# A change to a kernel

A Trainium2 kernel in raw Bass. Each change is traced through the code before it is run; then its result is given, and at the end why.

## The inputs

From the reference program:

~~~python
kernel_name = 'mk_decoder_preln_d1_seqx_r2_47a5e5'
~~~

The reference program's inputs, by name, type and shape:

~~~text
x: float32 [8, 224, 512]
ctx_512: float32 [8, 750, 256]
L0_attn_W_in: float32 [512, 2048]
L0_attn_conv_w: float32 [1024, 4]
L0_attn_conv_b: float32 [1024]
L0_attn_W_x: float32 [1024, 96]
L0_attn_W_dt: float32 [64, 1024]
L0_attn_b_dt: float32 [1024]
L0_attn_A_log: float32 [1024, 16]
L0_attn_D: float32 [1024]
L0_attn_W_out: float32 [1024, 512]
L0_xattn_Wq: float32 [512, 512]
L0_xattn_bq: float32 [512]
L0_xattn_Wk: float32 [256, 512]
L0_xattn_bk: float32 [512]
L0_xattn_Wv: float32 [256, 512]
L0_xattn_bv: float32 [512]
L0_xattn_Wo: float32 [512, 512]
L0_xattn_bo: float32 [512]
L0_ffn_rW1: float32 [512, 1024]
L0_ffn_rb1: float32 [1024]
L0_ffn_rW2: float32 [1024, 4]
L0_ffn_rb2: float32 [4]
L0_ffn_We1: float32 [4, 512, 2048]
L0_ffn_be1: float32 [4, 2048]
L0_ffn_We2: float32 [4, 2048, 512]
L0_ffn_be2: float32 [4, 512]
~~~

## The kernel

This version passes the check below. Parts that the changes do not touch are left out, as marked.

~~~python
from contextlib import ExitStack
import concourse.bass as bass
from concourse import mybir
F32 = mybir.dt.float32
F32R = mybir.dt.float32r
I32 = mybir.dt.int32
U32 = mybir.dt.uint32
ALU = mybir.AluOpType
ACT = mybir.ActivationFunctionType
AX = mybir.AxisListType
P = 128
EPS = 1e-5
B, L, DM = 8, 224, 512
T = B * L
TT = 112
NT = T // TT
KC = DM // P
DI = 1024
CC = DI // P
TAPS = 4
R, NS = 64, 16
XR = R + 2 * NS
GB = 2
G = B // GB
GL = GB * L
# ... lines 26 to 28 left out
CTX, CD = 750, 256
CT = 125
NC = CTX // CT
CK = CD // P
HEADS, DK = 16, 32
HALF = CTX // 2
RH = 1024
RC = RH // P
E, H = 4, 2048
HC = H // P
# ... lines 39 to 42 left out
def mamba_in(nc, x, W_in, conv_w, conv_b, W_x, W_dt, b_dt, ident_in, xb_d, z_d, dt_d, u_d, bc_d, xs_d):
    ctx = ExitStack()
    sems = []
    with ctx:
        def sb(name, shape, dt=F32):
            return ctx.enter_context(nc.sbuf_tensor("a_" + name, shape, dt))
        def sem(name):
            sems.append(nc.alloc_semaphore(name="a_" + name))
            return sems[-1]
# ... lines 52 to 62 left out
        xb = sb("xb", [P, CC, T])
# ... lines 64 to 70 left out
        ps = ctx.enter_context(nc.psum_tensor("a_ps", [P, 8, 512], F32))
# ... lines 72 to 136 left out
        def _(dve):
# ... lines 138 to 173 left out
            for c in range(CC):
# ... lines 175 to 178 left out
                nc.vector.tensor_scalar(zs[:].rearrange("p (g t) -> p g t", g=G), ps[:, q:q + 4, 0:GL], bdt[:, c:c + 1],
                                        0.0, ALU.add, ALU.max).then_inc(relu_done, 1)
                dve.wait_ge(relu_done, c + 1)
                dve.wait_ge(ln_done, c + 1)
                nc.vector.tensor_tensor(acc[:, c % 2], acc[:, c % 2], zs[:], ALU.add).then_inc(dt_done, 1)
        @block.scalar
        def _(act):
            for s in (padded, z_done, silu_done):
                act.sem_inc(s, 1)
            act.wait_ge(var_done, 1)
            nc.scalar.activation(rstd[:], rstd[:], ACT.Sqrt).then_inc(std_done, 1)
            for i in range(NT):
                act.wait_ge(transposed, i + 1)
                nc.scalar.activation(xnT[:, :, i * TT:(i + 1) * TT],
                                     ps[:, i % 2, 0:KC * TT].rearrange("p (k t) -> p k t", k=KC),
                                     ACT.Copy).then_inc(xnT_done, 1)
            act.wait_ge(pad_zeroed, 1)
            act.wait_ge(loaded, 16 * (N_LOADS - 1))
            def evacuate(c):
                for g in range(G):
                    act.wait_ge(xb_mm, c + 1)
                    nc.scalar.activation(xpad[:, GB * g:GB * g + GB, TAPS - 1:],
                                         ps[:, g, 0:GL].rearrange("p (b t) -> p b t", b=GB),
                                         ACT.Copy).then_inc(padded, 1)
            def gates(c):
# ... lines 204 to 209 left out
                nc.scalar.activation(out, acc[:, 0], ACT.Silu,
                                     bias=cb[:, bass.ds(c, 1)]).then_inc(silu_done, 1)
# ... lines 212 to 214 left out
            for c in range(CC):
# ... lines 216 to 221 left out
                nc.scalar.activation(av, ps[:, q:q + 4, 0:GL], ACT.Abs, bias=bdt[:, c:c + 1]).then_inc(soft_step, 1)
                act.wait_ge(soft_step, 2 * c + 1)
                nc.scalar.activation(a, a, ACT.Exp, scale=-1.0).then_inc(soft_step, 1)
                act.wait_ge(soft_step, 2 * c + 2)
                nc.scalar.activation(a, a, ACT.Ln, bias=1.0).then_inc(ln_done, 1)
        @block.tensor
        def _(pe):
# ... lines 229 to 238 left out
            with pe.Fori(0, CC) as c:
                for half, done in ((0, xb_mm), (1, z_mm)):
                    pe.wait_ge(w_in_loaded[half], c * 16 + 16)
                    pe.wait_ge(padded if half == 0 else z_done, c * G + 1 if half == 0 else c + 1)
# ... lines 243 to 249 left out
            for g in range(G):
                for c in range(CC):
                    ins = nc.tensor.matmul(ps[0:XR, g, 0:GL], wx[:, c], xb[:, c, g * GL:(g + 1) * GL],
# ... lines 253 to 255 left out
            for c in range(CC):
                if c >= 2:
                    pe.wait_ge(dt_done, c - 1)
                for g in range(G):
                    ins = nc.tensor.matmul(ps[:, 4 * (c % 2) + g, 0:GL], wdt[:, c * P:(c + 1) * P],
                                           xdbl[0:R, g * GL:(g + 1) * GL], start=True, stop=True)
# ... lines 262 to 268 stand in the diff
            return ctx.enter_context(nc.sbuf_tensor("s_" + name, shape, dt))
        def sem(name):
            return ctx.enter_context(nc.semaphore("s_" + name))
        ident = sb("ident", [P, P])
        A = sb("A", [P, CC, NS])
        Dv = sb("D", [P, CC])
        Bc = sb("Bc", [P, NS, GL])
        Cc = sb("Cc", [P, 2, NS, GL])
        decay = sb("decay", [P, DBUF, HS, GL])
# ... lines 278 to 290 stand in the diff
        b_loaded = sem("b_loaded")
# ... lines 292 to 303 stand in the diff
        def batch(gg, pair, c):
            return gg * (2 * GB) + (GB * pair + c // 4)
        UNITS = 2 * CC
        def unit(gg, pair, n):
            return gg * (2 * UNITS) + (pair * UNITS + n)
        def chunk(gg, pair, n):
            return gg * (2 * CC) + (pair * CC + n)
        def cols(t, gg, pair):
            return t[:, bass.ds(gg * (2 * GL) + pair * GL, GL)]
# ... lines 313 to 315 left out
        def _(sp):
            sp.dma_start(ident[:], ident_in).then_inc(consts, 16)
            sp.dma_start(A[:], A_log.rearrange("(c p) n -> p c n", p=P)).then_inc(consts, 16)
            sp.dma_start(Dv[:], D).then_inc(consts, 16)
            sp.dma_start(wk[:], Wk.rearrange("(k p) n -> p k n", p=P)).then_inc(consts, 16)
            sp.dma_start(wv[:], Wv.rearrange("(k p) n -> p k n", p=P)).then_inc(consts, 16)
            sp.dma_start(bkc[:], bk).then_inc(consts, 16)
            with sp.Fori(0, G // 2) as gg:
                for pair in range(2):
                    for c in range(CC):
                        sp.wait_ge(decay_done, unit(gg, pair, 2 * c + 1))
                        sp.wait_ge(ub_done, unit(gg, pair, 2 * c + 1))
                        for j, src in enumerate((dt_d, u_d)):
                            sp.dma_start(early[:, c % 2, j], cols(src[c], gg, pair)).then_inc(early_loaded[c % 2], 16)
                        if c == 0:
                            sp.wait_ge(ub_done, unit(gg, pair, UB_FREE))
                            sp.dma_start(Bc[:], cols(bc_d[0:NS], gg, pair).partition_broadcast(P)).then_inc(b_loaded, 16)
                        if c % 4 == 0:
                            b = batch(gg, pair, c)
                            sp.wait_ge(kv_free, b + 1)
                            sp.dma_start(cxT[:], ctxT_in[bass.ds(b, 1)].rearrange("a (k p) t -> p (a k) t", p=P)).then_inc(ctx_loaded, 16)
        @block.gpsimd
        def _(pool):
            nc.gpsimd.sem_inc(ub_done, UB_FREE)
            with pool.Fori(0, G // 2) as gg:
                for pair in range(2):
                    for c in range(CC):
# ... lines 343 to 345 left out
                        for s in range(2):
                            pool.wait_ge(sum_done, unit(gg, pair, 2 * c + s + 1))
                            u = early[:, c % 2, 1].unsqueeze(1).to_broadcast([P, HS, GL])
                            nc.gpsimd.tensor_tensor(h[:, (2 * c + s) % HBUF], Bc[:, s * HS:(s + 1) * HS], u,
                                                    ALU.mult).then_inc(ub_done, 1)
# ... lines 351 to 357 stand in the diff
            act.wait_ge(a_step, 1)
            nc.scalar.activation(A[:], A[:], ACT.Copy, scale=-1.0).then_inc(a_done, 1)
# ... lines 360 to 381 stand in the diff
                    act.dma_start(Cc[:, pair], cols(bc_d[NS:], gg, pair).partition_broadcast(P)).then_inc(c_loaded[pair], 16)
                    for c in range(CC):
                        wait_slot(act, early_loaded, gg, pair, c, 2)
                        for s in range(2):
                            act.wait_ge(scan_done, unit(gg, pair, 2 * c + s + 1))
                            for n in range(HS):
                                ins = nc.scalar.activation(decay[:, s, n], early[:, c % 2, 0], ACT.Exp,
                                                           scale=A[:, c, s * HS + n:s * HS + n + 1])
# ... lines 390 to 404 stand in the diff
        def _(dve):
# ... lines 406 to 421 stand in the diff
                    for n in range(UNITS):
                        c, s, buf = n // 2, n % 2, n % HBUF
                        dve.wait_ge(decay_done, unit(gg, pair, n + 1 + UB_FREE))
# ... lines 425 to 429 left out
                        nc.vector.tensor_tensor_scan(hv, decay[:, s].rearrange("p n t -> p (n t)"), hv, 0.0,
                                                     ALU.mult, ALU.add).then_inc(scan_done, 1)
                        dve.wait_ge(scan_done, unit(gg, pair, n + 1 + DBUF))
                        if n == 0:
# ... lines 434 to 441 stand in the diff
            pe.sem_inc(sum_done, HBUF)
            pe.sem_inc(kv_free, 1)
            pe.wait_ge(consts, 96)
            with pe.Fori(0, G // 2) as gg:
                for pair in range(2):
# ... lines 447 to 456 stand in the diff
                            pe.wait_ge(v_done, b * NC + max(i, 1))
                            for k in range(CK):
                                ins = nc.tensor.matmul(vps[0:CT, i % 2], cxT[:, k, i * CT:(i + 1) * CT], wv[:, k],
                                                       start=(k == 0), stop=(k == CK - 1))
                            ins.then_inc(v_mm, 1)
                        if q == 3:
                            pe.wait_ge(v_mm, b * NC + NC)
                            pe.sem_inc(kv_free, 1)
                        pe.wait_ge(y1_done, chunk(gg, pair, c + 1))
                        for s in range(2):
                            pe.wait_ge(hc_done, unit(gg, pair, 2 * c + s + 2 + UNITS))
                            for n in range(HS):
# ... lines 469 to 477 stand in the diff
            return ctx.enter_context(nc.sbuf_tensor("t_" + name, shape, dt))
        def sem(name):
            return ctx.enter_context(nc.semaphore("t_" + name))
        ident = sb("ident", [P, P])
        wout, wq = sb("wout", [P, CC, DM]), sb("wq", [P, KC, DM])
        wo, rw1, rw2 = sb("wo", [P, KC, DM]), sb("rw1", [P, KC, RH]), sb("rw2", [P, RC, E])
        bqc, bvc, rb1c = sb("bqc", [P, KC]), sb("bvc", [P, KC]), sb("rb1c", [P, RC])
# ... lines 485 to 493 stand in the diff
        probs = sb("probs", [TT, 3, CTX])
        pT = sb("pT", [CT, 2, 4, NC, L])
        oT = sb("oT", [P, KC, L])
        rh = sb("rh", [P, RC, L])
        lg = sb("lg", [TT, 2, E])
        st, mv, rstd = sb("st", [TT, 4, 6]), sb("mv", [TT, 4, 2]), sb("rstd", [TT, 2, 2])
# ... lines 500 to 512 stand in the diff
        def wait(eng, name, n):
            eng.wait_ge(S[name], n + 1)
        block = ctx.enter_context(nc.Block())
        @block.sync
        def _(sp):
            start(sp, "w_out w_q w_rest g_loaded x_loaded x2_stored xn_stored lg_stored")
            def rows(w):
                return w.rearrange("(k p) n -> p k n", p=P)
            def loads(b, used):
                if used is not None:
                    wait(sp, "out_mm", used * 2)
                sp.dma_start(gT[:], y_d[:, :, bass.ds(b * L, L)].rearrange("c p t -> p c t")).then_inc(S["g_loaded"], 16)
                if used is not None:
# ... lines 526 to 534 stand in the diff
                             v_d[bass.ds(b, 1), :, :, j * P:(j + 1) * P].rearrange("a i p d -> p (a i) d")).then_inc(v_loaded[j], 16)
            def store(done, n, dst, src, stored):
                def of(b):
                    wait(sp, done, b * n + n)
                    sp.dma_start(dst[bass.ds(b, 1)].rearrange("a p u d -> p (a u) d"), src[:]).then_inc(S[stored], 16)
                return of
            store_x2 = store("x2_done", 2, x2_d, xr[1], "x2_stored")
            store_xn = store("xn2", 2, xn_d, xn[1], "xn_stored")
            store_logits = store("lg_done", 2, logits_d, lg, "lg_stored")
            sp.dma_start(ident[:], ident_in).then_inc(S["w_out"], 16)
            loads(0, None)
# ... lines 546 to 563 stand in the diff
            for stored in ("x2_stored", "xn_stored", "lg_stored"):
# ... lines 565 to 580 stand in the diff
                for u in range(2):
                    wait(dve, "x" + nth + "_done", b * 2 + u + 1)
                    nc.vector.bn_stats(st[:, 2 * w + u], xr[w][:, u]).then_inc(S["stat" + nth], 1)
                wait(dve, "stat" + nth, b * 2 + 2)
                dve.sem_inc(S["stat_seen"])
# ... lines 586 to 589 left out
                nc.vector.tensor_scalar(r, mv[:, 2 * w:2 * w + 2, 1], EPS, None, ALU.add).then_inc(S["var" + nth], 1)
# ... lines 591 to 593 left out
                wait(dve, "xn" + nth + "_mm", b * 2)
                if w == 1:
                    wait(dve, "xn_stored", b * 16)
# ... lines 597 to 605 stand in the diff
                nc.vector.reciprocal(rinv[:, n:n + 1], rsum[:, n:n + 1]).then_inc(S["rinv_done"], 1)
                wait(dve, "rinv_done", b * ITEMS + n + 1)
                nc.vector.tensor_scalar(probs[:, n % 3], probs[:, n % 3], rinv[:, n:n + 1], None,
                                        ALU.mult).then_inc(S["norm_done"], 1)
            def outputs(b, j):
                wait(dve, "pv_mm", b * KC + j + 1)
                nc.vector.tensor_scalar(oT[:, j], ps[:, 6 + j % 2, 0:L], bvc[:, j:j + 1], None, ALU.add).then_inc(S["o_done"], 1)
            def logits(b):
                for u in range(2):
                    wait(dve, "lg_stored", b * 16)
                    wait(dve, "lg_mm", b * 2 + u + 1)
                    nc.vector.tensor_tensor(lg[:, u], ps[0:TT, 6 + u, 0:E], rb2r[0:TT], ALU.add).then_inc(S["lg_done"], 1)
            def batch(b, first):
                wait(dve, "x_loaded", b * 16 + 16)
                wait(dve, "x2_done", b * 2)
                for u in range(2):
                    wait(dve, "out_mm", b * 2 + u + 1)
                    nc.vector.tensor_tensor(xr[0][:, u], ps[0:TT, 4 + u], xt[:, u], ALU.add).then_inc(S["x1_done"], 1)
                norm(b, 0)
                if not first:
# ... lines 626 to 641 stand in the diff
                wait(dve, "x2_stored", b * 16)
                for u in range(2):
                    wait(dve, "wo_mm", b * 2 + u + 1)
                    wait(dve, "x1b_done", b * 2 + u + 1)
# ... lines 646 to 652 stand in the diff
                batch(b, False)
            logits(B - 1)
        @block.scalar
        def _(act):
            start(act, "std1 std2 xn1T xn2T exp_done turn_done rh_done")
            def deviation(b, w):
                wait(act, f"var{w + 1}", b + 1)
                nc.scalar.activation(rstd[:, w], rstd[:, w], ACT.Sqrt).then_inc(S[f"std{w + 1}"], 1)
            def turned_norm(b, w):
                for u in range(2):
                    wait(act, f"xn{w + 1}_mm", b * 2 + u + 1)
                    nc.scalar.activation(xnT[w][:, :, u * TT:(u + 1) * TT],
                                         ps[:, 6 + u, 0:KC * TT].rearrange("p (k t) -> p k t", k=KC),
                                         ACT.Copy).then_inc(S[f"xn{w + 1}T"], 1)
            def router(b):
                turned_norm(b, 1)
                for c in range(RC):
                    wait(act, "rh_mm", b * RC + c + 1)
                    nc.scalar.activation(rh[:, c], ps[:, c % 4, 0:L], ACT.Gelu, bias=rb1c[:, c:c + 1]).then_inc(S["rh_done"], 1)
            def exponentials(b, n):
# ... lines 673 to 679 stand in the diff
                j = h // 4
                wait(act, "turn_mm", b * ITEMS + n + 1)
                wait(act, "pv_mm", b * KC + max(j - 1, 0))
                nc.scalar.activation(pT[:, j % 2, h % 4, :, u * TT:(u + 1) * TT].rearrange("p (a i) t -> p a i t", a=2),
                                     ps[0:CT, 4:6, 0:3 * TT].rearrange("p a (i t) -> p a i t", i=3),
                                     ACT.Copy).then_inc(S["turn_done"], 1)
            def batch(b, first):
                deviation(b, 0)
                if not first:
                    router(b - 1)
                turned_norm(b, 0)
                exponentials(b, 0)
                for n in range(ITEMS):
                    if n + 1 < ITEMS:
                        exponentials(b, n + 1)
                    turned_probs(b, n)
                deviation(b, 1)
            batch(0, True)
            wait(act, "w_rest", 16 * N_REST)
            with act.Fori(1, B) as b:
                batch(b, False)
            router(B - 1)
        @block.tensor
        def _(pe):
            start(pe, "out_mm xn1_mm xn2_mm q_mm score_mm turn_mm pv_mm wo_mm rh_mm lg_mm")
# ... lines 705 to 711 left out
            def router(b):
                wait(pe, "o_done", b * KC + KC)
                turn_norm(b, 1)
                wait(pe, "xn2T", b * 2 + 2)
                for c in range(RC):
                    wait(pe, "rh_done", b * RC + max(c - 3, 0))
                    for k in range(KC):
                        ins = nc.tensor.matmul(ps[:, c % 4, 0:L], rw1[:, k, c * P:(c + 1) * P], xnT[1][:, k],
                                               start=(k == 0), stop=(k == KC - 1))
                    ins.then_inc(S["rh_mm"], 1)
                wait(pe, "rh_done", b * RC + RC)
                for u in range(2):
                    for c in range(RC):
                        ins = nc.tensor.matmul(ps[0:TT, 6 + u, 0:E], rh[:, c, u * TT:(u + 1) * TT], rw2[:, c],
                                               start=(c == 0), stop=(c == RC - 1))
                    ins.then_inc(S["lg_mm"], 1)
# ... lines 728 to 738 stand in the diff
                wait(pe, "turn_done", b * ITEMS + n)
                for i in range(NC):
                    ins = nc.tensor.transpose(ps[0:CT, 4 + i // 3, (i % 3) * TT:(i % 3 + 1) * TT],
                                              probs[:, n % 3, i * CT:(i + 1) * CT], ident[0:TT, 0:TT])
                ins.then_inc(S["turn_mm"], 1)
            def values(b, j):
                pe.wait_ge(v_loaded[j], b * 16 + 16)
                wait(pe, "turn_done", b * ITEMS + 8 * j + 8)
                wait(pe, "o_done", b * KC + max(j - 1, 0))
                for i in range(NC):
# ... lines 749 to 754 left out
            def batch(b, first):
                wait(pe, "g_loaded", b * 16 + 16)
                wait(pe, "x2_done", b * 2)
                for u in range(2):
                    for c in range(CC):
                        ins = nc.tensor.matmul(ps[0:TT, 4 + u], gT[:, c, u * TT:(u + 1) * TT], wout[:, c],
                                               start=(c == 0), stop=(c == CC - 1))
                    ins.then_inc(S["out_mm"], 1)
                if first:
                    wait(pe, "w_q", 16 * N_Q)
                else:
                    router(b - 1)
                wait(pe, "lg_done", b * 2)
                turn_norm(b, 0)
                wait(pe, "xn1T", b * 2 + 2)
                for j in range(KC):
# ... lines 771 to 782 stand in the diff
                    if n + 2 < ITEMS:
                        scores(b, n + 2)
                    turn_probs(b, n)
                    if n >= 8 and n % 8 == 1:
                        values(b, n // 8 - 1)
                values(b, KC - 1)
                if first:
                    wait(pe, "w_rest", 16 * N_REST)
                wait(pe, "o_done", b * KC + KC)
                for u in range(2):
                    for j in range(KC):
                        ins = nc.tensor.matmul(ps[0:TT, 4 + u], oT[:, j, u * TT:(u + 1) * TT], wo[:, j],
                                               start=(j == 0), stop=(j == KC - 1))
                    ins.then_inc(S["wo_mm"], 1)
            wait(pe, "w_out", 16 * N_OUT)
# ... lines 798 to 801 left out
def experts(nc, We1, be1, We2, be2, upper_in, ident_in, tile_starts_in, x2_d, xn_d, logits_d, xs_d, out):
    ctx = ExitStack()
    PAIRS = [(a, b) for a in range(E) for b in range(a + 1, E)]
    WG = 4
# ... lines 806 to 810 left out
    with ctx:
        def sb(name, shape, dt=F32):
            return ctx.enter_context(nc.sbuf_tensor("e_" + name, shape, dt))
        def sem(name):
            return ctx.enter_context(nc.semaphore("e_" + name))
# ... lines 816 to 820 left out
        one = sb("one", [P, 1])
# ... lines 822 to 839 left out
        ps = ctx.enter_context(nc.psum_tensor("e_ps", [P, 8, 512], F32))
# ... lines 841 to 843 left out
        S = {n: sem(n) for n in (
            "consts lg_loaded step ones_set exped n_loaded rank_mm slots_done tiles_done n_scattered "
            "w_high w_split waited x_loaded x_mm x_high x_split h_mm h_done h_high h_split l2_mm y_done y_stored "
            "x2_loaded combined out_stored").split()}
        w_first = [sem(f"w_first{i}") for i in range(4)]
        w_loaded = [sem(f"w_loaded{i}") for i in range(4)]
        r_gathered = [sem(f"r_gathered{i}") for i in range(4)]
        FIRST = {n: 1 + HC for n in ("h_mm", "h_done", "h_high", "h_split", "l2_mm")}
        def start(eng, names):
            for name in names.split():
                eng.sem_inc(S[name], FIRST.get(name, 1))
        def wait(eng, name, n):
            eng.wait_ge(S[name], n + FIRST.get(name, 1))
# ... lines 857 to 862 left out
        def weights(eng, n):
            e, g, second = n // (2 * WG), n % (2 * WG) // 2, n % 2
            src = We2[e].rearrange("(g c p) n -> g p c n", p=P, g=WG)[g] if second else \
                We1[e].rearrange("(k p) n -> p k n", p=P)[:, :, g * GW:(g + 1) * GW]
            eng.dma_start(stage[:, n % 4], src).then_inc(w_first[n] if n < 4 else w_loaded[n % 4], 16)
# ... lines 868 to 957 left out
        def _(dve):
# ... lines 959 to 1035 left out
                        v.tensor_tensor(y[:, s], ps[:, Y_BANK + s], b2[:, e], ALU.add).then_inc(S["y_done"], 1)
                expert_tiles(dve, e, tokens, results)
            dve.wait_ge(S["x2_loaded"], 16 * 4)
            for i in range(NT):
                x2 = stage[0:TT, i // 4, i % 4]
                dve.wait_ge(r_gathered[i // 4], 16 * 2 * 4)
                for k in range(2):
                    v.scalar_tensor_tensor(out=x2, in0=back[k][:, i // 4, i % 4], scalar=gate[:, k, i:i + 1],
                                           in1=x2, op0=ALU.mult, op1=ALU.add).then_inc(S["combined"], 1)
# ... lines 1045 to 1047 left out
        def _(act):
            start(act, "exped x_high h_done y_stored")
            wait(act, "step", 2)
            nc.scalar.activation(p[:], p[:], ACT.Exp).then_inc(S["exped"], 1)
            for n in range(2 * WG):
                wait_weights(act, n)
                nc.scalar.activation(parts(n)[0], stage[:, n % 4], ACT.Copy).then_inc(S["w_high"], 1)
            wait(act, "consts", 16 * N_CONST)
            wait(act, "tiles_done", 1)
            for e in range(E):
                def tokens(t):
                    wait(act, "x_mm", t + 1)
                    for b in range(2):
                        nc.scalar.activation(xTh[:, 2 * b:2 * b + 2].rearrange("p k t -> p (k t)"), ps[:, X_BANK + b],
                                             ACT.Copy).then_inc(S["x_high"], 1)
                def hidden(i, n, t):
                    for c in range(HC):
                        wait(act, "h_mm", n * HC + c + 1)
                        wait(act, "h_split", n * HC + c - RING + 1)
                        nc.scalar.activation(h[:, c % RING], ps[:, H_BANK + c % RING, 0:GT], ACT.Gelu,
                                             bias=b1[:, e * HC + c:e * HC + c + 1]).then_inc(S["h_done"], 1)
                    tokens(t + 1)
                    wait(act, "y_done", 2 * n + 2)
                    act.dma_start(xs_v[bass.ds(i + e * EG, 1)].rearrange("a p h d -> (a p) h d"), y[:]).then_inc(S["y_stored"], 16)
# ... lines 1072 to 1076 left out
        def _(pe):
# ... lines 1078 to 1090 left out
            for e in range(E):
                def tokens(t):
                    pe.wait_ge(S["x_loaded"], 16 * t + 17)
# ... lines 1094 to 1099 left out
                def tile(i, n, t):
                    wait(pe, "x_split", 2 * t + 2)
                    for step in range(HC + AHEAD):
# ... lines 1103 to 1114 left out
                        if step >= AHEAD:
# ... lines 1116 to 1119 left out
                            if c == 0:
                                wait(pe, "y_done", 2 * n)
                            wait(pe, "h_split", n * HC + c + 1)
                            for s in range(HALVES):
                                rows = slice(s * P, s * P + P)
                                ins = products(ps[:, Y_BANK + s], (hh[:, k, rows], hl[:, k, rows]),
                                               (w2h[:, g, c % CW], w2l[:, g, c % CW]), c == 0, c == HC - 1)
                            ins.then_inc(S["l2_mm"], 1)
                expert_tiles(pe, e, tokens, tile)
def decoder(nc, a, out):
    def scratch(name, shape):
# ... lines 1131 to 1145 stand in the diff
_INS = ["x", "ctx_512"] + ["L0_attn_" + n for n in ("W_in", "conv_w", "conv_b", "W_x", "W_dt", "b_dt", "A_log", "D", "W_out")] \
    + ["L0_xattn_" + n for n in ("Wq", "bq", "Wk", "bk", "Wv", "bv", "Wo", "bo")] \
    + ["L0_ffn_" + n for n in ("rW1", "rb1", "rW2", "rb2", "We1", "be1", "We2", "be2")]
# ... lines 1149 to 1167 left out
~~~

## The check

Each version is built for the chip and then run in the instruction-level simulator with its race detector on. The run must end, and the outputs must be finite and agree with the reference within bounds. A version can fail by a data race, a semaphore race, a deadlock, NaN or inf, wrong values, a read of memory that it has not written, or a refusal by the build. The simulator fills memory that was never written with NaN and refuses most reads of bytes that still belong to an earlier tile.

## Change 1, to the kernel above

~~~diff
--- before.py
+++ after.py
@@ -262,7 +262,7 @@
                 ins.then_inc(dt_mm, 1)
     nc.clear_and_free_semaphores(sems)
     nc.all_engine_barrier()
-def state_space(nc, A_log, D, ident_in, xb_d, z_d, dt_d, u_d, bc_d, y_d, ctxT_in, Wk, bk, Wv, k_d, v_d):
+def state_space(nc, A_log, D, ident_in, xb_d, z_d, dt_d, u_d, bc_d, y_d, ctxT_in, Wk, bk, Wv, kh_d, kl_d, v_d):
     ctx = ExitStack()
     with ctx:
         def sb(name, shape, dt=F32):
@@ -278,13 +278,12 @@
         h = sb("h", [P, HBUF, HS, GL])
         early = sb("early", [P, 2, 2, GL])
         late = sb("late", [P, 2, 2, GL])
-        y1 = sb("y1", [P, GL])
-        y = sb("y", [P, GL])
         wk, wv, bkc = sb("wk", [P, CK, DM]), sb("wv", [P, CK, DM]), sb("bkc", [P, KC])
         cxT = sb("cxT", [P, CK, CTX])
-        kT, v = sb("kT", [P, CTX]), sb("v", [CT, 2, DM])
+        kh, kl = sb("kh", [P, CTX], F32R), sb("kl", [P, CTX], F32R)
+        v = sb("v", [CT, 2, DM])
         ps = ctx.enter_context(nc.psum_tensor("s_ps", [P, 2, 512], F32))
-        kps = ctx.enter_context(nc.psum_tensor("s_kps", [P, 2, 512], F32))
+        kps = ctx.enter_context(nc.psum_tensor("s_kps", [P, 2, 2, 512], F32))
         vps = ctx.enter_context(nc.psum_tensor("s_vps", [P, 2, 512], F32))
         consts = sem("consts")
         a_step, a_done = sem("a_step"), sem("a_done")
@@ -292,12 +291,12 @@
         c_loaded = [sem("c_loaded0"), sem("c_loaded1")]
         early_loaded = [sem("early_loaded0"), sem("early_loaded1")]
         late_loaded = [sem("late_loaded0"), sem("late_loaded1")]
-        y_stored = sem("y_stored")
+        y_stored = [sem("y_stored0"), sem("y_stored1")]
         edge_done = sem("edge_done")
         decay_done, ub_done, scan_done, hc_done, sum_done, y1_done, y_done = (
             sem(n) for n in ("decay_done", "ub_done", "scan_done", "hc_done", "sum_done", "y1_done", "y_done"))
-        ctx_loaded, kv_free, k_mm, v_mm, k_done, v_done, k_stored = (
-            sem(n) for n in ("ctx_loaded", "kv_free", "k_mm", "v_mm", "k_done", "v_done", "k_stored"))
+        ctx_loaded, kv_free, k_mm, v_mm, k_done, k_split, v_done, kh_stored, kl_stored = (
+            sem(n) for n in ("ctx_loaded", "kv_free", "k_mm", "v_mm", "k_done", "k_split", "v_done", "kh_stored", "kl_stored"))
         v_stored = [sem("v_stored0"), sem("v_stored1")]
         V_TILES = [(0, 1), (2, 3), (4,), (5,)]
         block = ctx.enter_context(nc.Block())
@@ -351,7 +350,7 @@
         @block.scalar
         def _(act):
             act.sem_inc(decay_done, UB_FREE)
-            for s in (y_stored, k_stored, *v_stored, k_done, v_done):
+            for s in (kh_stored, kl_stored, *v_stored, *y_stored, k_done, v_done):
                 act.sem_inc(s, 1)
             act.wait_ge(consts, 96)
             nc.scalar.activation(A[:], A[:], ACT.Exp).then_inc(a_step, 1)
@@ -360,22 +359,27 @@
             act.wait_ge(a_done, 1)
             def store(gg, pair, c):
                 act.wait_ge(y_done, chunk(gg, pair, c + 3))
-                act.dma_start(cols(y_d[c], gg, pair), y[:]).then_inc(y_stored, 16)
+                act.dma_start(cols(y_d[c], gg, pair), late[:, c % 2, 0]).then_inc(y_stored[c % 2], 16)
             def keys_values(gg, pair, c):
                 b, q = batch(gg, pair, c), c % 4
                 act.wait_ge(k_mm, b * KC + (q + 1))
-                act.wait_ge(k_stored, b * (16 * KC) + (16 * q + 1))
-                nc.scalar.activation(kT[:].rearrange("p (a c) -> p a c", a=2), kps[:, :, 0:HALF], ACT.Identity,
+                act.wait_ge(kh_stored, b * (16 * KC) + (16 * q + 1))
+                act.wait_ge(k_split, b * KC + (q + 2))
+                nc.scalar.activation(kh[:].rearrange("p (a c) -> p a c", a=2), kps[:, c % 2, :, 0:HALF], ACT.Identity,
                                      bias=bkc[:, q:q + 1]).then_inc(k_done, 1)
                 for i in V_TILES[q]:
                     act.wait_ge(v_mm, b * NC + (i + 1))
                     act.wait_ge(v_stored[i % 2], b * (16 * NC // 2) + (16 * (i // 2) + 1))
                     nc.scalar.activation(v[:, i % 2], vps[0:CT, i % 2], ACT.Copy).then_inc(v_done, 1)
                 act.wait_ge(k_done, b * KC + (q + 2))
-                act.dma_start(k_d[bass.ds(b, 1), q].rearrange("a p t -> (a p) t"), kT[:]).then_inc(k_stored, 16)
+                act.dma_start(kh_d[bass.ds(b, 1), q].rearrange("a p t -> (a p) t"), kh[:].bitcast(F32)).then_inc(kh_stored, 16)
                 for i in V_TILES[q]:
                     act.wait_ge(v_done, b * NC + (i + 2))
                     act.dma_start(v_d[bass.ds(b, 1), i].rearrange("a p d -> (a p) d"), v[:, i % 2]).then_inc(v_stored[i % 2], 16)
+            def store_low_keys(gg, pair, c):
+                b, q = batch(gg, pair, c), c % 4
+                act.wait_ge(k_split, b * KC + (q + 3))
+                act.dma_start(kl_d[bass.ds(b, 1), q].rearrange("a p t -> (a p) t"), kl[:].bitcast(F32)).then_inc(kl_stored, 16)
             with act.Fori(0, G // 2) as gg:
                 for pair in range(2):
                     act.wait_ge(hc_done, unit(gg, pair, 1))
@@ -390,15 +394,21 @@
                             ins.then_inc(decay_done, 1)
                             if s == 0 and c >= 1:
                                 keys_values(gg, pair, c - 1)
-                        act.wait_ge(y_done, chunk(gg, pair, c + 1))
+                            if s == 0 and c >= 2:
+                                store(gg, pair, c - 2)
+                                store_low_keys(gg, pair, c - 2)
+                        act.wait_ge(y_stored[c % 2], gg * (16 * CC) + (16 * (pair * CC // 2 + c // 2) + 1))
                         for j, src in enumerate((xb_d, z_d)):
                             act.dma_start(late[:, c % 2, j], cols(src[c], gg, pair)).then_inc(late_loaded[c % 2], 16)
-                        if c >= 1:
-                            store(gg, pair, c - 1)
+                    store_low_keys(gg, pair, CC - 2)
                     keys_values(gg, pair, CC - 1)
+                    store(gg, pair, CC - 2)
                     store(gg, pair, CC - 1)
-            act.wait_ge(y_stored, 16 * G * CC + 1)
-            act.wait_ge(k_stored, 16 * B * KC + 1)
+                    store_low_keys(gg, pair, CC - 1)
+            for s in y_stored:
+                act.wait_ge(s, 16 * G * CC // 2 + 1)
+            act.wait_ge(kh_stored, 16 * B * KC + 1)
+            act.wait_ge(kl_stored, 16 * B * KC + 1)
             for s in v_stored:
                 act.wait_ge(s, 16 * B * NC // 2 + 1)
         @block.vector
@@ -406,16 +416,23 @@
             def outputs(gg, pair, c):
                 wait_slot(dve, late_loaded, gg, pair, c, 2)
                 dve.wait_ge(sum_done, unit(gg, pair, 2 * c + 2 + HBUF))
-                dve.wait_ge(y_done, chunk(gg, pair, c + 2))
-                nc.vector.scalar_tensor_tensor(out=y1[:], in0=late[:, c % 2, 0], scalar=Dv[:, c:c + 1],
+                xb = late[:, c % 2, 0]
+                nc.vector.scalar_tensor_tensor(out=xb, in0=xb, scalar=Dv[:, c:c + 1],
                                                in1=ps[:, c % 2, 0:GL], op0=ALU.mult, op1=ALU.add).then_inc(y1_done, 1)
                 dve.wait_ge(y1_done, chunk(gg, pair, c + 3))
-                dve.wait_ge(y_stored, gg * (32 * CC) + (16 * (pair * CC + c) + 1))
-                nc.vector.tensor_tensor(y[:], y1[:], late[:, c % 2, 1], ALU.mult).then_inc(y_done, 1)
+                nc.vector.tensor_tensor(xb, xb, late[:, c % 2, 1], ALU.mult).then_inc(y_done, 1)
+            def low_keys(gg, pair, c):
+                b, q = batch(gg, pair, c), c % 4
+                dve.wait_ge(k_done, b * KC + (q + 2))
+                dve.wait_ge(kl_stored, b * (16 * KC) + (16 * q + 1))
+                nc.vector.scalar_tensor_tensor(out=kl[:].rearrange("p (a c) -> p a c", a=2), in0=kps[:, c % 2, :, 0:HALF],
+                                               scalar=bkc[:, q:q + 1], in1=kh[:].bitcast(F32).rearrange("p (a c) -> p a c", a=2),
+                                               op0=ALU.add, op1=ALU.subtract).then_inc(k_split, 1)
             dve.sem_inc(scan_done, DBUF)
             dve.sem_inc(hc_done, UNITS + 1)
             dve.sem_inc(y1_done, 2)
             dve.sem_inc(y_done, 2)
+            dve.sem_inc(k_split, 2)
             dve.wait_ge(consts, 96)
             with dve.Fori(0, G // 2) as gg:
                 for pair in range(2):
@@ -434,8 +451,10 @@
                             dve.wait_ge(c_loaded[pair], gg * 16 + 16)
                         nc.vector.tensor_tensor(h[:, buf], h[:, buf], Cc[:, pair, s * HS:(s + 1) * HS],
                                                 ALU.mult).then_inc(hc_done, 1)
-                        if s == 1 and c >= 1:
+                        if s == 0 and c >= 1:
                             outputs(gg, pair, c - 1)
+                        if s == 1:
+                            low_keys(gg, pair, c)
                     outputs(gg, pair, CC - 1)
         @block.tensor
         def _(pe):
@@ -447,10 +466,10 @@
                     for c in range(CC):
                         b, q = batch(gg, pair, c), c % 4
                         pe.wait_ge(ctx_loaded, b * 16 + 16)
-                        pe.wait_ge(k_done, b * KC + (q + 1))
+                        pe.wait_ge(k_split, b * KC + (q + 1))
                         for a in range(2):
                             for k in range(CK):
-                                ins = nc.tensor.matmul(kps[:, a, 0:HALF], wk[:, k, q * P:(q + 1) * P],
+                                ins = nc.tensor.matmul(kps[:, c % 2, a, 0:HALF], wk[:, k, q * P:(q + 1) * P],
                                                        cxT[:, k, a * HALF:(a + 1) * HALF], start=(k == 0), stop=(k == CK - 1))
                         ins.then_inc(k_mm, 1)
                         for i in V_TILES[q]:
@@ -469,9 +488,11 @@
                                 ins = nc.tensor.matmul(ps[:, c % 2, 0:GL], ident[:], h[:, (2 * c + s) % HBUF, n],
                                                        start=(s == 0 and n == 0), stop=(s == 1 and n == HS - 1))
                             ins.then_inc(sum_done, 1)
-def attention(nc, x, k_d, v_d, y_d, W_out, Wq, bq, bv, Wo, bo, rW1, rb1, rW2, rb2, ident_in,
+def attention(nc, x, kh_d, kl_d, v_d, y_d, W_out, Wq, bq, bv, Wo, bo, rW1, rb1, rW2, rb2, ident_in,
               x2_d, xn_d, logits_d):
     ctx = ExitStack()
+    PARTS = ((0, kh_d), (1, kl_d), (2, kh_d))
+    EVEN = HALF + 1
     ITEMS = 2 * HEADS
     with ctx:
         def sb(name, shape, dt=F32):
@@ -485,9 +506,10 @@
         bor, rb2r = sb("bor", [P, DM]), sb("rb2r", [P, E])
         gT = sb("gT", [P, CC, L])
         xt = sb("xt", [TT, 2, DM])
-        kT = sb("kT", [P, KC, CTX])
+        k3 = sb("k3", [3 * DK, 2, 4, CTX], F32R)
         v = sb("v", [CT, NC, DM])
-        qz = sb("qz", [P, HEADS, L])
+        q3 = sb("q3", [3 * DK, HEADS, L], F32R)
+        qf, qh, ql = sb("qf", [P, KC, L]), sb("qh", [P, L], F32R), sb("ql", [P, L], F32R)
         xr = [sb("x1", [TT, 2, DM]), sb("x2", [TT, 2, DM])]
         xn = [sb("xn1", [TT, 2, DM]), sb("xn2", [TT, 2, DM])]
         xnT = [sb("xnT1", [P, KC, L]), sb("xnT2", [P, KC, L])]
@@ -500,13 +522,16 @@
         nmax, rsum, rinv = sb("nmax", [TT, ITEMS]), sb("rsum", [TT, ITEMS]), sb("rinv", [TT, ITEMS])
         ps = ctx.enter_context(nc.psum_tensor("t_ps", [P, 8, 512], F32))
         S = {n: sem(n) for n in (
-            "w_out w_q w_rest g_loaded x_loaded q_zeroed out_mm x1_done x2_done stat1 stat2 stat_seen mv1 mv2 var1 var2 "
+            "w_out w_q w_rest g_loaded x_loaded out_mm x1_done x2_done stat1 stat2 stat_seen mv1 mv2 var1 var2 "
             "std1 std2 rstd1 rstd2 xn1 xn2 xn1_mm xn2_mm xn1T xn2T "
-            "q_mm q_done score_mm max_done exp_done rinv_done norm_done turn_mm turn_done "
+            "q_mm q_full q_high q_low q_low_seen q_done q_moved score_mm max_done exp_done rinv_done norm_done turn_mm turn_done "
             "pv_mm o_done wo_mm x1b_done x2_stored xn_stored rh_mm rh_done lg_mm lg_done lg_stored").split()}
         k_loaded = [sem(f"k_loaded{j}") for j in range(KC)]
         v_loaded = [sem(f"v_loaded{j}") for j in range(KC)]
         N_OUT, N_Q, N_REST = 2, 3, 6
+        def item_scores(n):
+            flat = ps[0:TT].rearrange("p b n -> p (b n)")
+            return flat[:, 1024 * (n % 2):1024 * (n % 2) + 2 * 513].rearrange("p (a n) -> p a n", a=2)[:, :, 0:HALF]
         def start(eng, names):
             for name in names.split():
                 eng.sem_inc(S[name], 1)
@@ -526,9 +551,11 @@
                     wait(sp, "x1_done", used * 2)
                 sp.dma_start(xt[:], x[bass.ds(b, 1)].rearrange("a (u p) d -> p (a u) d", p=TT)).then_inc(S["x_loaded"], 16)
             def load_heads(b, used, j):
-                if used is not None:
-                    wait(sp, "score_mm", used * ITEMS - (ITEMS - 8 * j - 8))
-                sp.dma_start(kT[:, j], k_d[bass.ds(b, 1), j].rearrange("a p t -> (a p) t")).then_inc(k_loaded[j], 16)
+                if used is not None or j >= 2:
+                    wait(sp, "score_mm", (0 if used is None else used * ITEMS) + 8 * j - 8)
+                for part, src in PARTS:
+                    sp.dma_start(k3[part * DK:part * DK + DK, j % 2].bitcast(F32),
+                                 src[bass.ds(b, 1), j].rearrange("a (r p) t -> p (a r) t", p=DK)).then_inc(k_loaded[j], 16)
                 if used is not None:
                     wait(sp, "pv_mm", used * KC - (KC - j - 1))
                 sp.dma_start(v[:, :, j * P:(j + 1) * P],
@@ -546,18 +573,22 @@
             sp.dma_start(wout[:], rows(W_out)).then_inc(S["w_out"], 16)
             for dst, src in ((bqc[:], bq), (bvc[:], bv), (wq[:], rows(Wq))):
                 sp.dma_start(dst, src).then_inc(S["w_q"], 16)
-            for j in range(KC):
+            for j in range(2):
                 load_heads(0, None, j)
             for dst, src in ((bor[:], bo.partition_broadcast(P)), (wo[:], rows(Wo)), (rb1c[:], rb1), (rw1[:], rows(rW1)),
                              (rw2[:], rows(rW2)), (rb2r[:], rb2.partition_broadcast(P))):
                 sp.dma_start(dst, src).then_inc(S["w_rest"], 16)
+            for j in range(2, KC):
+                load_heads(0, None, j)
             with sp.Fori(1, B) as b:
                 loads(b, b)
-                for j in range(KC):
+                for j in range(2):
                     load_heads(b, b, j)
                 store_x2(b - 1)
                 store_xn(b - 1)
                 store_logits(b - 1)
+                for j in range(2, KC):
+                    load_heads(b, b, j)
             store_x2(B - 1)
             store_xn(B - 1)
             store_logits(B - 1)
@@ -565,16 +596,21 @@
                 wait(sp, stored, 16 * B)
         @block.gpsimd
         def _(pool):
-            start(pool, "q_zeroed x1b_done")
-            nc.gpsimd.memset(qz[:], 0.0).then_inc(S["q_zeroed"], 1)
+            start(pool, "x1b_done q_low_seen q_moved")
             wait(pool, "w_rest", 16 * N_REST)
             with pool.Fori(0, B) as b:
                 for u in range(2):
                     wait(pool, "xn1", b * 2 + u + 1)
                     nc.gpsimd.tensor_tensor(xr[0][:, u], xr[0][:, u], bor[0:TT], ALU.add).then_inc(S["x1b_done"], 1)
+                for j in range(KC):
+                    wait(pool, "q_low", b * KC + j + 1)
+                    pool.sem_inc(S["q_low_seen"])
+                    for h in range(4):
+                        ins = nc.gpsimd.tensor_copy(q3[2 * DK:3 * DK, 4 * j + h], ql[DK * h:DK * h + DK].bitcast(F32))
+                    ins.then_inc(S["q_moved"], 1)
         @block.vector
         def _(dve):
-            start(dve, "x1_done x2_done stat1 stat2 stat_seen mv1 mv2 var1 var2 rstd1 rstd2 xn1 xn2 q_done "
+            start(dve, "x1_done x2_done stat1 stat2 stat_seen mv1 mv2 var1 var2 rstd1 rstd2 xn1 xn2 q_full q_high q_low q_done "
                        "max_done rinv_done norm_done o_done lg_done")
             def norm(b, w):
                 nth = str(w + 1)
@@ -597,9 +633,20 @@
                 for u in range(2):
                     nc.vector.tensor_scalar(xn[w][:, u], xr[w][:, u], mv[:, 2 * w + u, 0:1], rstd[:, w, u:u + 1],
                                             ALU.subtract, ALU.mult).then_inc(S["xn" + nth], 1)
+            def queries(b, j):
+                wait(dve, "q_full", b * KC + j + 1)
+                wait(dve, "q_done", b * KC + j)
+                nc.vector.tensor_copy(qh[:], qf[:, j]).then_inc(S["q_high"], 1)
+                wait(dve, "q_high", b * KC + j + 1)
+                wait(dve, "q_moved", b * KC + j)
+                nc.vector.tensor_tensor(ql[:], qf[:, j], qh[:].bitcast(F32), ALU.subtract).then_inc(S["q_low"], 1)
+                for h in range(4):
+                    for part in range(2):
+                        ins = nc.vector.tensor_copy(q3[part * DK:part * DK + DK, 4 * j + h], qh[DK * h:DK * h + DK].bitcast(F32))
+                ins.then_inc(S["q_done"], 1)
             def negative_max(b, n):
                 wait(dve, "score_mm", b * ITEMS + n + 1)
-                nc.vector.tensor_reduce(nmax[:, n:n + 1], ps[0:TT, 2 * (n % 2):2 * (n % 2) + 2, 0:HALF], AX.XY, ALU.max,
+                nc.vector.tensor_reduce(nmax[:, n:n + 1], item_scores(n), AX.XY, ALU.max,
                                         negate=True).then_inc(S["max_done"], 1)
             def normalise(b, n):
                 wait(dve, "exp_done", b * ITEMS + n + 1)
@@ -626,16 +673,17 @@
                     logits(b - 1)
                 for j in range(KC):
                     wait(dve, "q_mm", b * KC + j + 1)
-                    for r in range(4):
-                        rows = slice(DK * r, DK * r + DK)
-                        ins = nc.vector.tensor_scalar(qz[rows, 4 * j + r], ps[rows, 4 + j % 2, 0:L], bqc[rows, j:j + 1],
-                                                      float(DK) ** -0.5, ALU.add, ALU.mult)
-                    ins.then_inc(S["q_done"], 1)
+                    wait(dve, "q_low", b * KC)
+                    nc.vector.tensor_scalar(qf[:, j], ps[:, 4 + j % 2, 0:L], bqc[:, j:j + 1], float(DK) ** -0.5,
+                                            ALU.add, ALU.mult).then_inc(S["q_full"], 1)
+                queries(b, 0)
                 negative_max(b, 0)
                 for n in range(ITEMS):
                     if n + 1 < ITEMS:
                         negative_max(b, n + 1)
                     normalise(b, n)
+                    if n % 8 == 1 and n < ITEMS - 8:
+                        queries(b, n // 8 + 1)
                     if n >= 8 and n % 8 == 3:
                         outputs(b, n // 8 - 1)
                 outputs(b, KC - 1)
@@ -646,7 +694,6 @@
                     nc.vector.tensor_tensor(xr[1][:, u], ps[0:TT, 4 + u], xr[0][:, u], ALU.add).then_inc(S["x2_done"], 1)
                 norm(b, 1)
             wait(dve, "w_q", 16 * N_Q)
-            wait(dve, "q_zeroed", 1)
             batch(0, True)
             wait(dve, "w_rest", 16 * N_REST)
             with dve.Fori(1, B) as b:
@@ -673,7 +720,7 @@
                 wait(act, "max_done", b * ITEMS + n + 1)
                 wait(act, "turn_mm", b * ITEMS + max(n - 2, 0))
                 nc.scalar.activation(probs[:, n % 3].rearrange("p (a c) -> p a c", a=2),
-                                     ps[0:TT, 2 * (n % 2):2 * (n % 2) + 2, 0:HALF], ACT.Exp, bias=nmax[:, n:n + 1],
+                                     item_scores(n), ACT.Exp, bias=nmax[:, n:n + 1],
                                      accum_out=rsum[:, n:n + 1]).then_inc(S["exp_done"], 1)
             def turned_probs(b, n):
                 h, u = n // 2, n % 2
@@ -728,11 +775,13 @@
             def scores(b, n):
                 h, u = n // 2, n % 2
                 if n % 8 == 0:
-                    pe.wait_ge(k_loaded[h // 4], b * 16 + 16)
+                    pe.wait_ge(k_loaded[h // 4], b * 48 + 48)
+                    wait(pe, "q_done", b * KC + h // 4 + 1)
+                    wait(pe, "q_moved", b * KC + h // 4 + 1)
                 wait(pe, "exp_done", b * ITEMS + max(n - 1, 0))
                 for a in range(2):
-                    ins = nc.tensor.matmul(ps[0:TT, 2 * (n % 2) + a, 0:HALF], qz[:, h, u * TT:(u + 1) * TT],
-                                           kT[:, h // 4, a * HALF:(a + 1) * HALF], start=True, stop=True)
+                    ins = nc.tensor.matmul(ps[0:TT, 2 * (n % 2) + a, 0:EVEN], q3[:, h, u * TT:(u + 1) * TT],
+                                           k3[:, h // 4 % 2, h % 4, a * (CTX - EVEN):a * (CTX - EVEN) + EVEN], start=True, stop=True)
                 ins.then_inc(S["score_mm"], 1)
             def turn_probs(b, n):
                 wait(pe, "norm_done", b * ITEMS + n + 1)
@@ -771,12 +820,12 @@
                     if j < 2:
                         wait(pe, "x1_done", b * 2 + 2)
                     else:
-                        wait(pe, "q_done", b * KC + j - 1)
+                        wait(pe, "q_full", b * KC + j - 1)
                     for k in range(KC):
                         ins = nc.tensor.matmul(ps[:, 4 + j % 2, 0:L], wq[:, k, j * P:(j + 1) * P], xnT[0][:, k],
                                                start=(k == 0), stop=(k == KC - 1))
                     ins.then_inc(S["q_mm"], 1)
-                wait(pe, "q_done", b * KC + KC)
+                wait(pe, "q_full", b * KC + KC)
                 scores(b, 0)
                 scores(b, 1)
                 for n in range(ITEMS):
@@ -1131,15 +1180,15 @@
         return nc.dram_tensor(name, shape, F32, kind="Internal").ap()
     xb_d, z_d, dt_d, u_d, y_d = (scratch(n, (CC, P, T)) for n in ("xb_d", "z_d", "dt_d", "u_d", "y_d"))
     bc_d = scratch("bc_d", (2 * NS, T))
-    k_d, v_d = scratch("k_d", (B, KC, P, CTX)), scratch("v_d", (B, NC, CT, DM))
+    kh_d, kl_d, v_d = scratch("kh_d", (B, KC, P, CTX)), scratch("kl_d", (B, KC, P, CTX)), scratch("v_d", (B, NC, CT, DM))
     x2_d, xn_d, logits_d = (scratch(n, (B, TT, 2, w)) for n, w in (("x2_d", DM), ("xn_d", DM), ("logits_d", E)))
     xs_d = scratch("xs_d", (XS, DM))
     s, t, f = "L0_attn_", "L0_xattn_", "L0_ffn_"
     mamba_in(nc, a["x"], a[s + "W_in"], a[s + "conv_w"], a[s + "conv_b"], a[s + "W_x"], a[s + "W_dt"], a[s + "b_dt"],
              a["identity"], xb_d, z_d, dt_d, u_d, bc_d, xs_d)
     state_space(nc, a[s + "A_log"], a[s + "D"], a["identity"], xb_d, z_d, dt_d, u_d, bc_d, y_d,
-                a["ctxT"], a[t + "Wk"], a[t + "bk"], a[t + "Wv"], k_d, v_d)
-    attention(nc, a["x"], k_d, v_d, y_d, a[s + "W_out"], a[t + "Wq"], a[t + "bq"], a[t + "bv"], a[t + "Wo"], a[t + "bo"], a[f + "rW1"], a[f + "rb1"], a[f + "rW2"], a[f + "rb2"],
+                a["ctxT"], a[t + "Wk"], a[t + "bk"], a[t + "Wv"], kh_d, kl_d, v_d)
+    attention(nc, a["x"], kh_d, kl_d, v_d, y_d, a[s + "W_out"], a[t + "Wq"], a[t + "bq"], a[t + "bv"], a[t + "Wo"], a[t + "bo"], a[f + "rW1"], a[f + "rb1"], a[f + "rW2"], a[f + "rb2"],
               a["identity"], x2_d, xn_d, logits_d)
     experts(nc, a[f + "We1"], a[f + "be1"], a[f + "We2"], a[f + "be2"], a["upper"], a["identity"], a["tile_starts"],
             x2_d, xn_d, logits_d, xs_d, out)
~~~

### Trace

1. The hunks in order.
- `state_space` takes `kh_d, kl_d` in place of `k_d`.
- `y1`, `y`, `kT` go; `kh`, `kl` (F32R) come; `kps` grows to [P, 2, 2, 512].
- `y_stored` becomes two semaphores; `k_split`, `kh_stored`, `kl_stored` are added.
- ACT: `store` reads `late[:, c % 2, 0]`; `keys_values` writes `kh` and waits on `k_split`; `store_low_keys` is new; stores move to c - 2; the `late` load waits on `y_stored[c % 2]`.
- DVE: `outputs` works in place on `late` and moves to `s == 0`; `low_keys(gg, pair, c)` is called at `s == 1`; `k_split` starts at 2.
- PE: the key matmul waits on `k_split` and writes `kps[:, c % 2, a]`.
- `attention`: `PARTS`, `EVEN`; `k3`, `q3`, `qf`, `qh`, `ql` replace `kT`, `qz`; new q semaphores; `item_scores`; `load_heads` issues three key DMAs; the heads of j = 2 and 3 load later; Pool copies `ql`; DVE gets `queries`; the score matmuls use `q3`, `k3`, width `EVEN`.
- `decoder`: scratch `kh_d`, `kl_d`.

2. PSUM in `state_space`: `ps` 2 banks, `kps` 2·2 = 4, `vps` 2, total 8. That is exactly the eight banks the Trainium skill's page PSUM — Partial Sum Buffer gives per partition. SBUF there loses 2·1792 + 3000 bytes and gains 6000 bytes, a net drop of 584 bytes.

3. Starting values. The waits are `k_done >= b*KC + q + 2` after one more increment, so `k_done` starts at 1 (ACT's loop). `k_split` starts at 2. `sum_done` starts at HBUF, `hc_done` at UNITS + 1 = 17, `decay_done` at UB_FREE. HBUF and UB_FREE are defined in lines left out; the next steps need only their offsets, which cancel.

4. First trip, gg = 0, pair = 0, DVE order. n = 0 (c = 0, s = 0): waits `decay_done >= 1 + UB_FREE`, scans, multiplies by `Cc`; `c >= 1` is false, so no `outputs`. n = 1 (c = 0, s = 1): waits `decay_done >= 2 + UB_FREE`, scans, multiplies, then `low_keys(0, 0, 0)`: b = 0, q = 0, `dve.wait_ge(k_done, 2)`. That needs ACT's `kh` activation in `keys_values(0, 0, 0)`.

5. Where does ACT reach `keys_values(0, 0, 0)`? ACT order: c = 0: decay s = 0, decay s = 1, wait `y_stored[0] >= 1` (met at start), `late` loads. c = 1: `wait_slot` on `early_loaded`, `act.wait_ge(scan_done, unit(0, 0, 3))`, decay s = 0, then `keys_values(0, 0, 0)`. `scan_done` starts at DBUF; `decay[:, s]` is indexed by s in {0, 1}, and DVE's own wait `n + 1 + DBUF` fits DBUF = 2, so 3 is the first scan, done before DVE stalls. The `early` load for c = 1 waits `decay_done` and `ub_done >= 3`, from units 0 and 1 at most. In `keys_values(0)`: `k_mm >= 1` (PE waits `k_split >= 1`, met), `kh_stored >= 1`, `k_split >= 2` (start value). The activation runs, `k_done` = 2. DVE waits `kl_stored >= 1`, runs, `k_split` = 3. Chunk 0 closes without a cycle.

6. Chunk 1. DVE n = 2: needs decay unit 2 (done at ACT c = 1, s = 0), then `outputs(0)` needs `late` of c = 0 and `sum_done` for c = 0; PE gives it after `hc_done`. n = 3 needs decay unit 3 (ACT c = 1, s = 1, waiting scan 2 done). Then `low_keys(1)` waits `k_done >= 3`, i.e. `keys_values(1)`, reached at ACT c = 2, s = 0 after the decay there. That decay waits `scan_done >= 5`, three scans; done. `keys_values(1)` waits `k_mm >= 2`: PE c = 1 follows PE c = 0's sums, waits `k_split >= 2`; met. `k_split >= 3`: met by `low_keys(0)`. Then `store(0)` waits `y_done >= 3`, one output; met. `store_low_keys(0)` waits `k_split >= 3`; met, and its completion gives `kl_stored` = 17, which `low_keys(1)` needs. The middle trips run one chunk apart in the same pattern.

7. `kl` reuse: `low_keys(1)` waits `kl_stored >= 17`, so the store of q = 0 has landed. `kh` reuse: `keys_values(q)` waits `k_split >= q + 2`, so `low_keys(q-1)` has read it. `kps` slot: PE's `k_split >= q + 1` means `low_keys(q-2)` finished with the same slot. All three are ordered.

8. End of the pair. DVE n = 15: `low_keys(7)` waits `k_done >= b*4 + 5` with b = 1: 9. ACT after its c loop: `store_low_keys(6)` (`k_split >= 4 + 2 + 3 = 9`, seven `low_keys` done), `keys_values(7)` gives `k_done` = 9. Before that, ACT at c = 7 waits `y_stored[1] >= 16*3 + 1 = 49`: stores of c = 1, 3, 5; `store(5)` was issued at c = 7, s = 0. Met. `store(6)` waits output 6, run at n = 14; `store(7)` waits output 7, after `low_keys(7)`; ACT has already raised `k_done`. No cycle. Across b: `kl_stored >= 64 + 1` for c = 4 equals four stores; `store_low_keys(3)` is issued at c = 5, s = 0, after `keys_values(4)` and `store(3)` (which waits output 3, run at n = 8), its own wait being `k_split >= 6`. Met.

9. `late` in place: the load of c waits the store of c - 2, which waited `y_done`; DVE's reads are finished. PE's `ps` slot waits `y1_done >= c + 1`, start 2, output c - 2; the move of `outputs` to s = 0 makes it earlier only.

10. `item_scores`: flat offset 1024·(n % 2); a = 0 reads [0, 375) of the first bank; a = 1 starts at 513, column 1 of the second bank, 375 wide. The a = 1 matmul uses keys 374..749 (CTX - EVEN = 374) into columns 0..375, so columns 1..375 hold keys 375..749. For n odd the slice ends at 2050 < 4096. All read columns are written. The operand is a view of all of `ps` with a later step of 513 that crosses into the next bank; the SBUF page of the Trainium skill measures such PSUM reads as landing in the next bank of the same partition.

11. Products: rows of `q3` are qh, qh, ql; rows of `k3` are kh, kl, kh. The sum is qh·kh + qh·kl + ql·kh, contraction 96 partitions from partition 0. Every row of `q3` is written per head (DVE 0..63, Pool 64..95), so dropping the memset and `q_zeroed` removes no needed zeros.

12. `k3` slot j % 2. Wait `score_mm` offset: b = 0, j = 2: 8 scores, so j = 0 is done. b = 1, j = 0: 32 - 8 = 24, covering j = 2 of batch 0, the last user of slot 0. b = 1, j = 1: 32. Each `k_loaded[j]` gets 48 per batch, waited in full. SP order at b: `load_heads(b, b, 1)` waits all of batch b-1's scores and its `pv_mm` up to j = 1, then stores b-1; j = 2 waits 8 scores of batch b, which need `router(b-1)` and `lg_done`, not blocked: `store_logits(b-1)` waits `lg_done`, made in DVE's batch b before queries. `norm(b,1)` needs `xn_stored` of b-1, issued earlier. Closed.

13. `q3` overwrite across batches: `queries(b, j)` writes heads 4j..4j+3 after batch b-1's scores, since DVE consumed every `score_mm` of b-1; Pool follows `q_low`. `ql` reuse waits `q_moved`, `qh` reuse waits `q_done`, `qf` waits `q_low >= b*KC`. Pool waits `w_rest` first; those loads precede the heads of j = 2 and 3 on SP, so scores(0,0) is reachable.

14. Legality and space. Pool copies from partitions 32h to 64..95, SBUF only, 32-aligned. The DVE copies shift by quadrants with one input. SBUF change in `attention`: minus 12000 + 14336, plus `k3` 24000, `q3` 14336, `qf` 3584, `qh`/`ql` 1792: plus 17376 bytes. Rough printed total: weights 16+8+8+16 KiB, `pT` 2·4·6·224·4 = 43008 bytes, `probs` 9000, `v` 12288, `xr`/`xn`/`xt` 20480, `xnT` 7168, `gT`, `rh` 14336, others about 8 KiB, new 43712: near 207,300 bytes, about 5,500 bytes under the usable space of about 212,800.

15. Weighing. No deadlock and no unordered access came out of the trace. The riskiest new access is `low_keys` reading `kps[:, c % 2]` and `kh` against ACT's activation on the same banks; `dve.wait_ge(k_done, b * KC + (q + 2))` closes it. Remaining risk lies in the build (float32r operands, SBUF margin) and in waits on counts that several increments meet. The forecast is a pass.

Verdict before the run: it passes the check (chance of passing: 62 in 100).

### Result

The version failed with a data race.

~~~text
RaceCondition: Serialization hazard (Pool instruction with Q7 core 4 writing SBUF partitions 64-79 then Pool instruction with Q7 core 0 writing SBUF partitions 64-79): the earlier instruction is Pool instruction #95 and engine Pool is only synchronized with Pool instructions through #93 when the current instruction issues; two Q7 cores both reading, or both writing, the same 16 SBUF partitions at the same time can corrupt data and hang the Pool engine (seen on trn2 hardware). Make the Pool engine wait for the earlier instruction's completion before it issues the current one.
Earlier instruction:
I-3853 :  PL TensorTensor wait:S[t_xn1]>=R[Pool_tmp_3850] out=[dt.float32@t_x1_set+512:[[1024, 112], [1, 512]]] in=[dt.float32@t_x1_set+512:[[1024, 112], [1, 512]], dt.float32@t_bor_set:[[512, 112], [1, 512]]] op=AluOpType.add  update:S[t_x1b_done]++1
Current instruction:
I-3860 :  PL TensorCopy out=[dt.float32r@t_q3_set+229376:[[3584, 32], [1, 224]]] in=[dt.float32@t_ql_set:[[224, 32], [1, 224]]] 
~~~

## Trying a fix

The message pairs two unordered Pool instructions. #95 is the `x1b_done` add for u = 1 (offset 512), on 112 partitions from 0, so core 4 writes 64-79. The current copy has no number: offset 229376 = 64·3584 is `q3[2 * DK:3 * DK, 0]`, j = h = 0, where cores count from the operand's start and core 0 writes 64-79. Pool is synchronized only through #93. `wait(pool, "q_low", ...)` cannot cover the add: DVE reaches `queries(b, 0)` without waiting on `x1b_done`. The new `tensor_copy` line set it off. Pool needs both adds finished; one wait ahead of the j loop gives that for all copies. Copies among themselves use cores 0 and 1 alike, and the next trip's adds follow `q_moved` through PE's scores and DVE's `xn1`.

~~~diff
--- before.py
+++ after.py
@@ -603,4 +603,5 @@
                     wait(pool, "xn1", b * 2 + u + 1)
                     nc.gpsimd.tensor_tensor(xr[0][:, u], xr[0][:, u], bor[0:TT], ALU.add).then_inc(S["x1b_done"], 1)
+                wait(pool, "x1b_done", b * 2 + 2)
                 for j in range(KC):
                     wait(pool, "q_low", b * KC + j + 1)
~~~

`x1b_done` starts at 1 and gains 2 per batch, so the wait for 2b + 3 is met exactly when both adds of batch b have completed. They need only `xn1` and `w_rest`, neither of which depends on this batch's queries, so no cycle forms and no space is used. The remaining risk is a second fault behind the first, in the unexecuted float32r scores, the bank-crossing `item_scores` or the later batches; a pass is more likely. Chance of passing: 80 in 100.

The patched version passed the check.

The run confirms that one Pool wait for both adds is enough in the simulator; the patched version was not run on a chip. The patch cures the fault and keeps the whole change. It gives up only the overlap of the last add with Pool's first copies of the batch. No other printed place needs mending. The ordering of the next trip's adds through `score_mm` and `xn1` recounts correctly, and the run drew no objection to it.

## Why change 1 failed

The rule that decides the case stands in the message: two Q7 cores must not both read, or both write, the same 16 SBUF partitions at once, even in different tensors. The Trainium skill's page GPSIMD Engine Reference adds that consecutive Pool instructions are no barrier between cores.

The adds also stand in the passing kernel. There no Pool operand in the printed lines of `attention` shifts partitions, so each 16-partition group stayed with one core.

The trace in hindsight. Step 14 closed the Pool copies on legality alone: "Pool copies from partitions 32h to 64..95, SBUF only, 32-aligned." Step 13 ordered them only against other engines, as in "Pool follows `q_low`". Both in effect assumed that Pool program order separates the copies from the `xr[0]` adds just before them, or that different tensors cannot conflict.

No step looked at the copy's neighbours on Pool. A partition-shifted Pool operand, together with the GPSIMD page's warning on unsynchronised cores, should have kept that question open.

Step 15's "no unordered access came out of the trace" therefore left out a pair that no step had examined, and its forecast of a pass was false. The access it named riskiest, `low_keys` on `kps`, was not the one, and its list of remaining risks (the build, the SBUF margin, waits on shared counts) left out the Pool cores. The orderings in steps 8 and 12 hold, and the patched version, which leaves those lines alone, passed.

To carry over. When a change adds a GpSimd compute instruction, count the cores of each operand from that operand's start partition. Check whether a different core reads in an earlier GpSimd instruction a 16-partition group that the new one reads, or writes one that the new one writes, even in another tensor. The input and output of the new instruction may start on the same partition and still meet this case, if the earlier operands start elsewhere. Then look for a wait by GpSimd on that earlier instruction's completion semaphore, or, where it is compute, on that of a GpSimd compute instruction that follows it, for a chain of waits from either through other engines back to GpSimd, or for an explicit GpSimd drain, because queue order does not supply the ordering.
